# A change to a kernel

A Trainium2 kernel in raw Bass. Each change is traced through the code before it is run; then its result is given, and at the end why.

## The inputs

From the reference program:

~~~python
kernel_name = 'mk_adaln_d1_jaxref_r8_b07b06'
~~~

The reference program's inputs, by name, type and shape:

~~~text
L0_attn_x: float32 [4, 1024, 128]
L0_attn_A_log: float32 [128, 16]
L0_attn_B_param: float32 [128, 16]
L0_attn_C_param: float32 [128, 16]
L0_attn_log_dt: float32 [128]
L0_attn_in_w: float32 [256, 128]
L0_attn_in_b: float32 [256]
L0_attn_out_w: float32 [128, 128]
L0_attn_out_b: float32 [128]
L0_attn_ln_g: float32 [128]
L0_attn_ln_b: float32 [128]
L0_ffn_W_proj: float32 [128, 128]
L0_ffn_b_proj: float32 [128]
L0_ffn_W_gate: float32 [128, 8]
L0_ffn_W1: float32 [8, 128, 512]
L0_ffn_b1: float32 [8, 512]
L0_ffn_ln1_g: float32 [8, 512]
L0_ffn_ln1_b: float32 [8, 512]
L0_ffn_W2: float32 [8, 512, 128]
L0_ffn_b2: float32 [8, 128]
L0_ffn_ln_g: float32 [128]
L0_ffn_ln_b: float32 [128]
L0_c: float32 [4, 128]
L0_wmod: float32 [128, 768]
~~~

## The kernel

This version passes the check below. Parts that the changes do not touch are left out, as marked.

~~~python
import concourse.bass as bass
from concourse import mybir
from contextlib import ExitStack
FP32 = mybir.dt.float32
BF16 = mybir.dt.bfloat16
I32 = mybir.dt.int32
ALU = mybir.AluOpType
ACT = mybir.ActivationFunctionType
AX = mybir.AxisListType
P = 128
B, L, D = 4, 1024, 128
NS = 16
IC = L // P
NT = B * IC
HT = IC // 2
N = B * L
E, H = 8, 512
KC = H // P
CAPACITY = int(2.0 * N / E)
MAX_TILES = N // P + E - 1
QD = 32
JQ = P // QD
LN_EPS = 1e-5
LOG_LO = -18.420680743952367
PJ = D + E
HALVES = (slice(0, NT // 2), slice(NT // 2, NT))
OHC = 8
ACT_OHC = 2
RANGES = ((0, 24), (24, 8))
# ... lines 30 to 38 left out
class Steps:
    def __init__(self, eng, sem):
        self.eng, self.sem, self.base, self.n = eng, sem, 0, 0
    def mark(self, ins):
        ins.then_inc(self.sem, 1)
        self.n += 1
        return self.now()
    def now(self):
        return self.base + self.n
    def settle(self, upto=None):
        self.eng.wait_ge(self.sem, self.now() if upto is None else upto)
    def enter(self, i, per):
        self.start, self.per = self.base + self.n, per
        self.base, self.n = self.start + i * per, 0
    def leave(self, rounds):
        assert self.n == self.per, (self.n, self.per)
        self.base, self.n = self.start + rounds * self.per, 0
def adaln_program(nc, x, A_log, B_param, C_param, log_dt, in_w, in_b, out_w, out_b, ln_g, ln_b,
                  W_proj, b_proj, W_gate, W1, b1, ln1_g, ln1_b, W2, b2, f_ln_g, f_ln_b, c, wmod, out):
    k_pad = nc.dram_tensor("k_pad", [D, 2 * P], FP32, kind="Internal").ap()
    la_rows = nc.dram_tensor("la_rows", [D, NS], FP32, kind="Internal").ap()
    rows = nc.dram_tensor("rows", [N, 3 * D], FP32, kind="Internal").ap()
    out_rows = out.rearrange("b l d -> (b l) d")
    ctx = ExitStack()
    with ctx:
        def sb(name, shape, dt=FP32):
            return ctx.enter_context(nc.sbuf_tensor(name, shape, dt))
        def sem(name):
            return ctx.enter_context(nc.semaphore(name))
        X = sb("X", [P, B, IC, D])
        Hh = sb("Hh", [P, B, IC, D])
        U = sb("U", [P, IC, B, D])
        Z = sb("Z", [P, IC, B, D])
# ... lines 72 to 75 left out
        SBk = sb("SBk", [P, QD, JQ, IC * B])
        V = sb("V", [P, QD, P])
        Wst = sb("Wst", [P, (D + 1) * NS])
        XF = U[:, :, :, :].rearrange("p a b d -> p (a b) d")
        KN = BIG[:, 0:NS * P].rearrange("p (n l) -> p n l", n=NS)
        NR = sb("NR", [P, IC, D])
        NTt = sb("NTt", [P, IC, P])
        YT2 = V[:, 0:IC, :]
        YS = sb("YS", [P, 2, 4, P])
        St = sb("St", [P, IC, QD, B])
        Stmp = sb("Stmp", [P, QD, B])
# ... lines 87 to 99 left out
        AL = sb("AL", [P, NS])
        BP = sb("BP", [P, NS])
        CP = sb("CP", [P, NS])
        LD = sb("LD", [P, 1])
        EA = sb("EA", [P, NS])
        DT = sb("DT", [P, 1])
        LA32 = sb("LA32", [P, QD])
        CB32 = sb("CB32", [P, QD])
        LAT = sb("LAT", [P, QD])
        CBT = sb("CBT", [P, QD])
        AQ = sb("AQ", [P, QD])
# ... lines 111 to 118 left out
        lower = sb("lower", [P, P], BF16)
        onesb = sb("onesb", [P, P], BF16)
# ... lines 121 to 126 left out
        lngc = sb("lngc", [P, 1])
        lnbc = sb("lnbc", [P, 1])
# ... lines 129 to 132 left out
        WPG = sb("WPG", [P, PJ])
        WPB = sb("WPB", [P, B, PJ])
        row_in = sb("row_in", [P, 2 * D])
        in_bias = sb("in_bias", [1, 2 * D])
        outb = sb("outb", [P, D])
        row_pj = sb("row_pj", [3 * B, PJ])
# ... lines 139 to 145 stand in the diff
        b1r = sb("b1r", [QD, P])
        b1p = sb("b1p", [QD, 3, P], BF16)
        b2n = sb("b2n", [E, P])
        b2r = sb("b2r", [E, P])
        b2p = sb("b2p", [E, 3, P], BF16)
        BR = BIG[0:3, 2 * E * H:2 * E * H + (E * H + E * D) // 2].bitcast(BF16)
# ... lines 152 to 160 left out
        half = sb("half", [P, IC])
        flat_w = Wst[:, 0:D * NS]
        LG = flat_w[:, 0:NT * E].rearrange("p (t e) -> p t e", e=E)
        top = sb("top", [P, NT])
        flat_r = V[:, IC:IC + 12].rearrange("p g r -> p (g r)")
        RA = flat_r[:, 0:NT * E].rearrange("p (t e) -> p t e", e=E)
        def by_expert(slot, k):
            at = NT * E * (1 + slot) + RANGES[k][0] * E
            return flat_r[:, at:at + RANGES[k][1] * E].rearrange("p (e t) -> p e t", e=E)
        tot, inc, pos, sel = ([by_expert(slot, k) for k in range(2)] for slot in range(4))
        Mb = sb("Mb", [P, NT, E], BF16)
        erev = sb("erev", [P, E])
        k128 = sb("k128", [P, IC])
        seg = [sb(f"seg{k}", [P, E, n]) for k, (_, n) in enumerate(RANGES)]
        cmpk = flat_w[:, 1024:1024 + E * IC].rearrange("p (e i) -> p e i", e=E)
# ... lines 176 to 178 left out
        one8 = sb("one8", [P, E])
        place, drop, tilf, begin = (V[:, IC + 15, NT * q:NT * q + NT] for q in range(4))
        placei = sb("placei", [P, NT], I32)
        rowi = sb("rowi", [P, NT], I32)
        tili = sb("tili", [P, NT], I32)
        rowb = sb("rowb", [P, NT], BF16)
        rown = sb("rown", [P, RANGES[0][1]])
        tilb = sb("tilb", [P, NT], BF16)
        iota_b = sb("iota_b", [P, P], BF16)
        giota_b = sb("giota_b", [P, MAX_TILES], BF16)
        tiota_b = sb("tiota_b", [P, NT], BF16)
        giota = sb("giota", [P, MAX_TILES])
        flat_s = SBk[:].rearrange("p g j m -> p (g j m)")
        OR = flat_s[:, 0:NT * P // 2].bitcast(BF16).rearrange("p (t r) -> p t r", t=NT)
        OT = flat_s[:, NT * P // 2:NT * P // 2 + NT * 3 * MAX_TILES // 2].bitcast(BF16).rearrange(
            "p (t c g) -> p t c g", t=NT, c=3)
        gcmp = V[:, IC + 12:IC + 15].rearrange("p g r -> p (g r)")[:, 0:E * MAX_TILES].rearrange("p (e g) -> p e g", e=E)
# ... lines 196 to 208 left out
        FO = flat_w[:, NT * E:NT * E + RING * D].rearrange("p (u d) -> p u d", u=RING)
# ... lines 210 to 213 left out
        PS = ctx.enter_context(nc.psum_tensor("PS", [P, 8, 512], FP32))
        MODP = PS[:, 6:8, :].rearrange("p k (a m d) -> p (k a) m d", a=2, m=2)
        s_x = sem("x_loaded")
        s_ssm = sem("decay_params_loaded")
        s_bcp = sem("coefficients_loaded")
        s_c = sem("c_loaded")
# ... lines 220 to 225 stand in the diff
        s_iota = sem("iotas_ready")
        s_id = sem("identity_ready")
        s_one = sem("ones_ready")
        s_ec = sem("exp_c_ready")
        s_silu = sem("silu_c_ready")
        s_ea = sem("decay_exps_ready")
        s_la = sem("log_decay_ready")
        s_ke = sem("kernel_exps_ready")
        s_cb = sem("kernel_factors_ready")
# ... lines 235 to 243 left out
        s_sbz = sem("block_states_zeroed")
# ... lines 245 to 247 left out
        s_mod = sem("modulation_rows")
# ... lines 249 to 256 left out
        s_r1 = sem("small_products")
        s_wge = sem("router_weight_copied")
        s_sel = sem("bias_selectors_ready")
        s_r2 = sem("projection_bias_products")
        s_r2c = sem("projection_bias_copied")
        s_r2e = sem("projection_bias_ready")
# ... lines 263 to 269 stand in the diff
        s_rh = sem("modulated_rstds_ready")
        s_nb = sem("norm_shifts_ready")
        s_var1 = sem("hidden_variance_ready")
        s_rsd1 = sem("hidden_rstd_ready")
        s_n = sem("norm_rows_ready")
        s_tp = sem("rows_transposed")
# ... lines 276 to 285 left out
        s_yz = sem("gated_bank_ready")
# ... lines 287 to 329 left out
        def proj_banks(q):
            at = 2 if q in SPARE_BANK_UNITS else 6
            return PS[:, at:at + 2, :]
        def bc(ap, shape):
            return ap.to_broadcast(shape)
        def row_onehots(c):
            return nc.vector.tensor_tensor(OR[:, OHC * c:OHC * c + OHC], bc(iota_b[:].unsqueeze(1), [P, OHC, P]),
                                     bc(rowb[:, OHC * c:OHC * c + OHC].unsqueeze(2), [P, OHC, P]), ALU.is_equal)
        block = ctx.enter_context(nc.Block())
        @block.sync
        def _(sp):
# ... lines 341 to 347 stand in the diff
                                 (bpc[:], b_proj.rearrange("(d a) -> d a", a=1)),
                                 (row_pj[:, 0:D], bass.AP(tensor=b_proj.tensor, offset=0, ap=[[0, 3 * B], [1, D]]))):
                    sp.dma_start(dst, src).then_inc(s_w, 16)
                for b in range(1, B):
                    sp.dma_start(X[:, b], x[b].rearrange("(i p) d -> p i d", p=P)).then_inc(s_x, 16)
            sp.wait_ge(s_la, 1)
            sp.dma_start(la_rows, LA32[:, 0:NS]).then_inc(s_ld, 16)
            sp.wait_ge(s_ld, 16)
            sp.dma_start(Wst[:, 0:D * NS],
                         bass.AP(tensor=la_rows.tensor, offset=0, ap=[[0, P], [1, D * NS]])).then_inc(s_lb, 16)
            sp.wait_ge(s_kp, 1)
            sp.dma_start(k_pad, KP[:]).then_inc(s_kd, 16)
            for dst, src in ((gb1[:, 0, :], ln1_g.rearrange("e (k p) -> (e k) p", p=P)),
                             (gb1[:, 1, :], ln1_b.rearrange("e (k p) -> (e k) p", p=P)),
                             (b1n[:], b1.rearrange("e (k p) -> (e k) p", p=P)), (b2n[:], b2)):
                sp.dma_start(dst, src).then_inc(s_e, 16)
            for row, src in ((lngb[:, 0, :], f_ln_g), (lngb[:, 1, :], f_ln_b), (outb[:], out_b)):
                sp.dma_start(row, bass.AP(tensor=src.tensor, offset=0, ap=[[0, P], [1, D]])
                             ).then_inc(s_bc, 16)
            def toeplitz(k):
                for j in range(JQ):
                    src = bass.AP(tensor=k_pad.tensor, offset=(QD * j + 4 * k) * 2 * P,
                                  ap=[[1, P], [2 * P, 4], [1, P]])
                    sp.dma_start(T[:, SLOT[k], :, j, :], src).then_inc(s_t[k], 16)
            sp.wait_ge(s_kd, 16)
            for k in INSIDE[:TRING]:
                toeplitz(k)
            for k in range(TRING, 8):
                sp.wait_ge(s_in, TRING)
                toeplitz(k)
            sp.wait_ge(s_y, 8)
            sp.dma_start(W1s, W1.rearrange("e d h -> d e h")).then_inc(s_w12, 16)
            sp.dma_start(W2s, W2.rearrange("e (k q) d -> q e k d", q=P)).then_inc(s_w12, 16)
            sp.wait_ge(s_b3, 2)
            for q in range(3):
                sp.dma_start(BR1[q:q + 1].rearrange("p e h -> p (e h)"), b1p[:, q, :]).then_inc(s_br, 16)
                sp.dma_start(BR2[q:q + 1].rearrange("p e d -> p (e d)"), b2p[:, q, :]).then_inc(s_br, 16)
            sp.wait_ge(s_gl, 1)
            for b in range(B):
                sp.dma_start(rows[b * L:(b + 1) * L, 2 * D:3 * D].rearrange("(i p) d -> p i d", p=P),
                             bc(GL[:, b:b + 1, :], [P, IC, D])).then_inc(s_xf, 16)
            for b in range(B):
                for h in range(2):
                    q, i = 2 * b + h, HT * h
                    at = b * L + i * P
                    sp.wait_ge(s_x1b, q + 1)
                    sp.dma_start(rows[at:at + HT * P, D:2 * D].rearrange("(i p) d -> p i d", p=P),
                                 Hh[:, b, i:i + HT]).then_inc(s_xf, 16)
                    sp.dma_start(out[b, i * P:(i + HT) * P].rearrange("(i p) d -> p i d", p=P),
                                 Hh[:, b, i:i + HT]).then_inc(s_pre, 16)
                sp.wait_ge(s_pje, 2 * b + 2)
                sp.dma_start(rows[b * L:(b + 1) * L, 0:D].rearrange("(i p) d -> p i d", p=P),
                             XF[:, b * IC:(b + 1) * IC, :]).then_inc(s_xf, 16)
            sp.wait_ge(s_pre, 16 * 2 * B)
            for u in range(RING):
                sp.wait_ge(s_sc[u], 16 * (MAX_TILES // RING))
        @block.gpsimd
        def _(pool):
            g = nc.gpsimd
            step = Steps(pool, s_pool)
            def count_up(dst, n, base, per, channel):
                return g.iota(dst, pattern=[[per, n]], base=base, channel_multiplier=channel,
                              allow_small_or_imprecise_dtypes=True)
            step.mark(g.memset(ident[:], 0.0))
            step.mark(g.memset(onesb[:], 1.0))
            count_up(iota_d[:], P, P - 1, -1, 0)
            count_up(iota_d1[:], P, P, -1, 0)
            count_up(part[:], 1, 0, 0, 1)
            count_up(left[:], 1, P - 1, 0, -1).then_inc(s_iota, 1)
            step.settle()
            g.affine_select(out=ident[:], in_=ident[:], pattern=[[-1, P]], compare_op=ALU.not_equal, fill=1.0,
                            base=0, channel_multiplier=1).then_inc(s_id, 1)
            g.memset(half[:], -0.5)
            g.memset(Wst[:, D * NS:], 0.0)
            g.memset(one_row[:], 1.0)
            step.mark(g.memset(pick[:], 0.0))
            g.memset(row_in[:], 0.0)
# ... lines 425 to 430 stand in the diff
            def v_exponents(c):
                n = QD // 4
                g.tensor_tensor(V[:, c * n:c * n + n, :], bc(iota_d1[:].unsqueeze(1), [P, n, P]),
                                bc(LAT[:, c * n:c * n + n].unsqueeze(2), [P, n, P]), ALU.mult).then_inc(s_vl, 1)
            def rstd(w, h, ready, done, count):
                pool.wait_ge(ready, count)
# ... lines 437 to 445 stand in the diff
                rstd(1, 1 - h, s_vh, s_rh, q)
                rstd(0, 1 - h, s_vx, s_rx, q + 2)
            def kernel_factors(k):
                half_n = slice(8 * k, 8 * k + 8)
                step.mark(g.tensor_tensor(KN[:, half_n], KN[:, half_n],
                                          bc(CB32[:, half_n].unsqueeze(2), [P, 8, P]), ALU.mult))
# ... lines 452 to 455 left out
            pool.wait_ge(s_cb, 1)
# ... lines 457 to 464 left out
            for n in (4, 2):
                kernel_sum(n)
            step.settle()
            g.tensor_tensor(KP[:, 0:P], KN[:, 0], KN[:, 1], ALU.add).then_inc(s_kp, 1)
            for q in range(4, 2 * B - 1):
                norm_step(q, q % 2)
# ... lines 471 to 505 stand in the diff
            for b in range(B):
                g.tensor_tensor(Hh[:, b], Hh[:, b], bc(outb[:].unsqueeze(1), [P, IC, D]), ALU.add).then_inc(s_hb, 1)
            pool.wait_ge(s_gl, 1)
            for q in range(2 * B):
                if q >= 2:
# ... lines 511 to 513 left out
                if q < 2 * B - DVE_NORMS:
                    pool.wait_ge(s_rh, 2 * B + q + 1)
                    g.tensor_tensor(nb[:, q % 2, :], neg[:, q % 2, :], rs[:, 1, q % 2, :], ALU.mult).then_inc(s_nb, 1)
# ... lines 517 to 520 left out
                g.tensor_tensor(Hh[:, u, i:i + HT], X[:, u, i:i + HT], bc(GLB[:, u:u + 1, :], [P, HT, D]),
                                ALU.add).then_inc(s_x1b, 1)
            for n, half_t in enumerate(HALVES):
                pool.wait_ge(s_ot, n + 1)
                g.tensor_tensor(OT[:, half_t, 1, :], OT[:, half_t, 0, :],
                                bc(tiota_b[:, half_t].unsqueeze(2), [P, NT // 2, MAX_TILES]),
                                ALU.mult).then_inc(s_ott, 1)
# ... lines 528 to 555 left out
                if t > RING:
                    scatter(t - RING - 1)
        @block.scalar
        def _(act):
            a = nc.scalar
            with nc.allow_non_contiguous_dma("c transposed"):
# ... lines 562 to 585 stand in the diff
            a.copy(outwT[:], PS[:, 5, 0:D])
            a.copy(wprT, PS[:, 5, D:2 * D]).then_inc(s_etr, 1)
            act.wait_ge(s_rp, 1)
            a.copy(row_in[0:1, :], PS[0:1, 4, 0:2 * D]).then_inc(s_rc, 1)
            act.wait_ge(s_gp, 1)
            for m in range(2):
# ... lines 592 to 595 left out
            a.copy(row_pj[:, D:PJ], PS[0:3 * B, 5, 272:280]).then_inc(s_msc, 1)
            def tiles(buf, b, h):
                return buf[:, bass.ds(b, 1), HT * h:HT * h + HT, :].rearrange("p a i d -> p (a i) d")
            def normed(src, b, h, before, turned, clear):
# ... lines 600 to 603 left out
                for i in range(HT):
                    last = a.activation(NR[:, HT * h + i, :], tiles(src, b, h)[:, i, :], ACT.Identity,
# ... lines 606 to 610 left out
            def split_uz(b, h):
                act.wait_ge(s_uz, 2 * b + h + 1)
                src = PS[:, 2 + 2 * h:4 + 2 * h, :].rearrange("p k (a c) -> p (k a) c", a=2)
                a.copy(U[:, HT * h:HT * h + HT, bass.ds(b, 1), :].rearrange("p i a d -> p (i a) d"), src[:, :, 0:D])
                a.activation(Z[:, HT * h:HT * h + HT, bass.ds(b, 1), :].rearrange("p i a d -> p (i a) d"),
                             src[:, :, D:2 * D], ACT.Silu).then_inc(s_uze, 1)
            normed(Hh, 0, 0, 0, s_tp, False)
            act.wait_ge(s_lb, 16)
            a.activation(Wst[:, 0:D * NS], Wst[:, 0:D * NS], ACT.Exp,
# ... lines 620 to 633 left out
            a.copy(gb1T[:].rearrange("p m e k -> p (m e k)"), PS[:, 2, 0:2 * QD]).then_inc(s_etr, 1)
            act.wait_ge(s_r2, 1)
            a.copy(row_pb[:], PS[0:3 * B, 1, 0:PJ]).then_inc(s_r2c, 1)
            act.wait_ge(s_vl, 4)
            a.activation(V[:], V[:], ACT.Exp).then_inc(s_v, 1)
            act.wait_ge(s_sbz, B)
            def block_states(c2):
                act.wait_ge(s_st, c2 + 1)
                half_g = slice(16 * c2, 16 * c2 + 16)
                for j in (2, 3):
                    a.copy(SBk[QD * j:QD * j + QD, half_g, j, :].rearrange("p g (i b) -> p i g b", b=B),
                           St[QD * j:QD * j + QD, :, half_g]).then_inc(s_sbd[c2], 1)
            block_states(0)
            for k in range(8):
# ... lines 648 to 650 left out
                dst = YS[:, k % 2, :, P - 1:P]
                dst = bass.AP(tensor=dst.tensor, offset=dst.offset, ap=[*dst.ap[:-1], [-1, P]])
                a.copy(dst, PS[:, k, :].rearrange("p (g q) -> p g q", g=4)).then_inc(s_ys, 1)
# ... lines 654 to 661 left out
            def projected(q):
                act.wait_ge(s_pj, q + 1)
                src = proj_banks(q).rearrange("p k (a c) -> p (k a) c", a=2)
                a.copy(LG[:, HT * q:HT * q + HT, :], src[:, :, D:PJ]).then_inc(s_lg, 1)
                a.copy(XF[:, HT * q:HT * q + HT, :], src[:, :, 0:D]).then_inc(s_pje, 1)
# ... lines 667 to 671 left out
            for q in range(2 * B + LAG + 1):
# ... lines 673 to 675 left out
                if 0 <= n < 2 * B - DVE_NORMS:
                    normed(X, n // 2, n % 2, 2 * B, s_tp3, n >= 2)
# ... lines 678 to 685 left out
            for c4 in range(ACT_OHC):
                for t in range(OHC * c4, OHC * c4 + OHC):
                    last = a.activation(OR[:, t], iota_b[:], ACT.Square, bias=rown[:, t:t + 1])
                last.then_inc(s_far, 1)
            for c4 in range(ACT_OHC):
                act.wait_ge(s_far, c4 + 1)
                near = OR[:, OHC * c4:OHC * c4 + OHC]
                a.activation(near, near, ACT.Relu, bias=one8[:, 0:1], scale=-1.0).then_inc(s_oh, 1)
# ... lines 694 to 697 left out
            def copy_xt(t, u, first):
                act.wait_ge(s_xp, t + 1)
                if not first:
                    act.wait_ge(s_h, t - RING + 1)
                a.copy(XT[:, u, :], PS[:, 4, 0:P]).then_inc(s_xt, 1)
            def gelu(t, u, first):
                e = act.value_load(texpi[0:1, bass.ds(t, 1)], min_val=0, max_val=E - 1)
                act.wait_ge(s_hp, t + 1)
                if not first:
# ... lines 707 to 721 left out
            for t in range(MAX_TILES - RING, MAX_TILES):
                gelu(t, t % RING, False)
        @block.vector
        def _(dve):
            v = nc.vector
            step = Steps(dve, s_dve)
# ... lines 728 to 733 stand in the diff
            step.settle()
            step.mark(v.tensor_scalar(EA[:], EA[:], DT[:, 0:1], -1.0, ALU.mult, ALU.mult))
            step.settle()
            v.tensor_scalar(LA32[:, 0:NS], EA[:], LOG_LO, 0.0, ALU.max, ALU.min).then_inc(s_la, 1)
            dve.wait_ge(s_iota, 1)
            for m in range(2):
                last = v.tensor_scalar(below[:, m:m + 1], part[0:3 * B], B * (m + 1) - 0.5, -1.0, ALU.is_ge, ALU.mult)
            last.then_inc(s_bel, 1)
            dve.wait_ge(s_la, 1)
            v.transpose(LAT[:], LA32[:]).then_inc(s_la, 1)
            dve.wait_ge(s_ec, 1)
            step.mark(v.tensor_scalar(ecT[:], ecT[:], 1.0, None, ALU.add))
            step.settle()
# ... lines 747 to 758 stand in the diff
                c = 4 * w + 2 * h
                v.memset(tick[:, c:c + 1], 0.0)
                for i in range(HT):
                    last = v.bn_stats(st[:, w, h, i, :], src[:, i, :])
                return last
            def row_means(w, h):
# ... lines 765 to 769 left out
            def shifts(h):
                return v.scalar_tensor_tensor(nb[:, h, :], mv[:, 1, h, :, 0], -1.0, rs[:, 1, h, :],
                                              ALU.mult, ALU.mult)
            def modulate(b, h, first=False, last=False):
                q, o = 2 * b + h, 1 - h
                if not first:
                    step.settle()
# ... lines 777 to 782 stand in the diff
                for i in range(HT):
                    ins = v.scalar_tensor_tensor(dst[:, i, :], src[:, i, :], mv[:, 0, h, i, 0:1], ca1,
                                                 ALU.subtract, ALU.mult)
                scaled = step.mark(ins)
                if not last:
                    step.settle(sums_x)
                    row_means(0, o).then_inc(s_vx, 1)
                if not first:
                    dve.wait_ge(s_rh, q)
                    shifts(o).then_inc(s_nb, 1)
                dve.wait_ge(s_rx, q + 1)
                step.settle(scaled)
                for i in range(HT):
                    ins = v.scalar_tensor_tensor(dst[:, i, :], dst[:, i, :], rs[:, 0, h, i:i + 1], sa,
                                                 ALU.mult, ALU.add)
# ... lines 798 to 803 stand in the diff
                    step.settle()
# ... lines 805 to 815 stand in the diff
            with nc.vector.Fori(1, B) as b:
                step.enter(b - 1, 8)
                modulate(b - 1, 1)
                modulate(b, 0)
                step.leave(B - 1)
            modulate(B - 1, 1, last=True)
# ... lines 822 to 826 left out
            step.mark(v.tensor_copy(shift3[:].rearrange("p (m b) -> p m b", b=B),
                                    bc(misc[:, 0:B].unsqueeze(1), [P, 3, B])))
            step.mark(v.tensor_scalar(scale1[:], misc[:, B:2 * B], 1.0, None, ALU.add))
            step.mark(v.tensor_copy(WPG[:, 0:D], wpr[:]))
            step.mark(v.tensor_copy(WPG[:, D:PJ], misc[:, 2 * B:2 * B + E]))
            step.settle()
            for b in range(B):
                last = v.tensor_scalar(WPB[:, b, :], WPG[:], scale1[:, b:b + 1], None, ALU.mult)
            last.then_inc(s_wge, 1)
            dve.wait_ge(s_me, 1)
            for m in range(2):
                step.mark(v.scalar_tensor_tensor(GT, MOD[:, m], -1.0, MOD[:, m], ALU.mult, ALU.max))
                step.mark(v.tensor_scalar(GT2, MOD[:, m], 0.0, 2.0, ALU.is_ge, ALU.mult))
# ... lines 840 to 843 left out
                step.mark(v.tensor_tensor(MOD[:, m], GT, GT2, ALU.mult))
                step.settle()
            dve.wait_ge(s_bc, 48)
            v.tensor_tensor(GL[:], MOD[:, 1], bc(lngb[:, 0:1, :], [P, B, D]), ALU.mult)
            v.tensor_tensor(GLB[:], MOD[:, 1], bc(lngb[:, 1:2, :], [P, B, D]), ALU.mult).then_inc(s_gl, 1)
# ... lines 849 to 861 left out
            for c2 in range(2):
                dve.wait_ge(s_sin, c2 + 1)
                half_g = slice(16 * c2, 16 * c2 + 16)
                sin = PS[:, 6 + c2, :].rearrange("p (g i b) -> p i g b", i=IC, b=B)
                S, decay, tmp = St[:, :, half_g], bc(AQ[:, half_g].unsqueeze(2), [P, 16, B]), Stmp[:, half_g]
                step.mark(v.tensor_copy(S[:, 1], sin[:, 0]))
                step.settle()
                for i in range(1, IC - 1):
                    step.mark(v.tensor_tensor(tmp, S[:, i], decay, ALU.mult))
# ... lines 871 to 874 left out
                v.tensor_tensor(S, S, bc(CBT[:, half_g].unsqueeze(2).unsqueeze(3), [P, 16, IC, B]),
                                ALU.mult).then_inc(s_st, 1)
                dve.wait_ge(s_st, c2 + 1)
                if c2 == 0:
                    dve.wait_ge(s_sbz, B)
                for j in (0, 1):
                    v.tensor_copy(SBk[QD * j:QD * j + QD, half_g, j, :].rearrange("p g (i b) -> p i g b", b=B),
                                  St[QD * j:QD * j + QD, :, half_g]).then_inc(s_sbd[c2], 1)
                if c2 == 0:
                    dve.wait_ge(s_r2c, 1)
                    step.mark(v.tensor_tensor(row_pb[:], row_pb[:], row_pj[:], ALU.add))
                    step.settle()
                    three_parts(row_pb[:], part_pb[:], part_pb[:]).then_inc(s_r2e, 1)
            for k in range(8):
# ... lines 889 to 897 stand in the diff
                xb = X[:, b, HT * h:HT * h + HT, :]
                ps = PS[:, 2 + h, :].rearrange("p (i d) -> p i d", d=D)
                step.mark(v.tensor_scalar(ps, ps, 10.0, -10.0, ALU.min, ALU.max))
                step.settle()
                step.mark(v.tensor_tensor(ps, ps, bc(MOD[:, 0, b:b + 1, :], [P, HT, D]), ALU.mult))
                step.settle()
# ... lines 904 to 912 left out
                v.tensor_scalar(neg[:, h, :], mv[:, 1, h, :, 0], -1.0, None, ALU.mult)
                v.tensor_scalar(ve[:, 1, h, :], mv[:, 1, h, :, 1], LN_EPS, None, ALU.add).then_inc(s_vh, 1)
            def normed_here(q):
# ... lines 916 to 918 left out
                for i in range(HT):
                    last = v.tensor_scalar(NR[:, HT * h + i, :], X[:, q // 2, HT * h + i, :],
                                           mv[:, 1, h, i, 0:1], rs[:, 1, h, i:i + 1], ALU.subtract, ALU.mult)
# ... lines 922 to 924 left out
            def assign(k):
# ... lines 926 to 928 left out
                step.mark(v.tensor_reduce(top[:, rng], LG[:, rng], AX.X, ALU.max))
                step.settle()
                step.mark(v.tensor_tensor(RA[:, rng], LG[:, rng], bc(top[:, rng].unsqueeze(2), wide), ALU.is_equal))
                step.settle()
                step.mark(v.tensor_tensor(RA[:, rng], RA[:, rng], bc(erev[:].unsqueeze(1), wide), ALU.mult))
                step.settle()
                step.mark(v.tensor_reduce(top[:, rng], RA[:, rng], AX.X, ALU.max))
                step.settle()
                v.tensor_tensor(Mb[:, rng], bc(erev[:].unsqueeze(1), wide), bc(top[:, rng].unsqueeze(2), wide),
# ... lines 938 to 940 left out
            def running_counts(k):
# ... lines 942 to 950 left out
                step.mark(v.tensor_tensor_scan(flat(inc[k]), flat(seg[k][:]), flat(tot[k]), 0.0, ALU.mult, ALU.add))
                step.settle()
            def places(k):
# ... lines 954 to 960 left out
                step.mark(v.tensor_tensor(sel[k], pos[k], Mb[:, rng].rearrange("p t e -> p e t"), ALU.mult))
                step.settle()
                step.mark(v.tensor_reduce(place[:, rng], sel[k].rearrange("p e t -> p t e"), AX.X, ALU.add))
                step.settle()
                step.mark(v.tensor_copy(placei[:, rng], place[:, rng]))
                step.mark(v.tensor_scalar(drop[:, rng], place[:, rng], float(CAPACITY), float(2 * NT),
                                          ALU.is_ge, ALU.mult))
# ... lines 968 to 971 left out
                if k == 0:
                    v.tensor_scalar(rown[:, rng], rowi[:, rng], -1.0, None, ALU.mult).then_inc(s_rown, 1)
# ... lines 974 to 986 left out
            step.mark(v.tensor_tensor(cmpk, bc(nte[:].unsqueeze(2), [P, E, IC]), bc(k128[:].unsqueeze(1), [P, E, IC]),
                                      ALU.is_gt))
            step.settle()
            step.mark(v.tensor_reduce(nte[:], cmpk, AX.X, ALU.add))
            step.settle()
            step.mark(v.tensor_tensor_scan(tend[:], one8[:], nte[:], 0.0, ALU.mult, ALU.add))
# ... lines 993 to 995 left out
            step.mark(v.tensor_tensor(RA, Mb[:], bc(tbeg[:].unsqueeze(1), [P, NT, E]), ALU.mult))
            places(1)
            step.mark(v.tensor_reduce(begin, RA, AX.X, ALU.add))
# ... lines 999 to 1003 left out
            wide = [P, NT // 2, MAX_TILES]
            for half_t in HALVES:
                v.tensor_tensor(OT[:, half_t, 0, :], bc(giota_b[:].unsqueeze(1), wide),
                                bc(tilb[:, half_t].unsqueeze(2), wide), ALU.is_equal).then_inc(s_ot, 1)
            dve.wait_ge(s_row, 2)
            for c4 in range(ACT_OHC + 1, NT // OHC):
# ... lines 1010 to 1013 left out
            step.mark(v.tensor_scalar(idg, idf[:, 1, :], float(P), None, ALU.mult))
            step.mark(v.tensor_scalar(ids, idf[:, 0, :], -float(2 * N), float(2 * N), ALU.mult, ALU.add))
# ... lines 1016 to 1022 left out
            step.mark(v.tensor_tensor(gcmp, bc(giota[:].unsqueeze(1), [P, E, MAX_TILES]),
                                      bc(tend[:].unsqueeze(2), [P, E, MAX_TILES]), ALU.is_ge))
            step.settle()
            step.mark(v.tensor_reduce(texp[:, 1:1 + MAX_TILES], gcmp.rearrange("p e g -> p g e"), AX.X, ALU.add))
# ... lines 1027 to 1033 left out
            def expert_step(t, k, rounds=None):
# ... lines 1035 to 1048 left out
                if not static or 1 <= t <= MAX_TILES:
# ... lines 1050 to 1052 left out
                    v.tensor_scalar(NH[:, w, :], PS[:, w, :], mv1[:, w, 0, 0:1], rs1[:, w, 0:1],
                                    ALU.subtract, ALU.mult).then_inc(s_nh, 1)
                token = XG[:, (k - RING - 1) % XRING]
                if final:
                    if rounds is not None:
                        dve.wait_ge(s_sc[w], 16 * rounds)
                    v.scalar_tensor_tensor(FO[:, w, :], PS[:, 5 + w, 0:D], mv1[:, w, 1, 0:1], token[:, 2 * D:3 * D],
                                           ALU.subtract, ALU.mult).then_inc(s_fo, 1)
# ... lines 1061 to 1066 left out
                if final:
                    dve.wait_ge(s_rsd1, t)
                    dve.wait_ge(s_fo, t - RING)
                    v.scalar_tensor_tensor(FO[:, w, :], FO[:, w, :], rs1[:, w, 1:2], token[:, D:2 * D],
                                           ALU.mult, ALU.add).then_inc(s_f, 1)
# ... lines 1072 to 1089 left out
        def _(pe):
            m = nc.tensor
            def fill(bank, rows, n):
# ... lines 1093 to 1095 left out
            pe.wait_ge(s_one, 1)
# ... lines 1097 to 1099 left out
            for b in range(B):
                m.matmul(MODP[:, b].rearrange("p m d -> p (m d)"), bc(scT[:, b:b + 1], [P, P]), wmf[:, 0:2 * D],
                         start=True, stop=False, skip_group_check=True)
                m.matmul(MODP[:, b, 1, :], ones3[0:1, :], ones3[0:1, :], start=False, stop=True,
                         skip_group_check=True).then_inc(s_mod, 1)
# ... lines 1105 to 1107 left out
            for k, col in enumerate((2, 5)):
                for b in range(B):
                    last = m.matmul(PS[:, 2 + k, b * D:b * D + D], bc(scT[:, b:b + 1], [P, P]), wm[:, col, :],
                                    start=True, stop=True)
            last.then_inc(s_gp, 1)
            pe.wait_ge(s_w, 80)
# ... lines 1114 to 1120 stand in the diff
            pe.wait_ge(s_etr, 1)
            m.matmul(PS[:, 5, 256:260], wm[:, 3, :], scT[:], start=True, stop=True)
            m.matmul(PS[:, 5, 260:264], wm[:, 4, :], scT[:], start=True, stop=True)
            m.matmul(PS[:, 5, 264:272], wprT, wgt[:], start=True, stop=True)
            m.matmul(PS[0:3 * B, 5, 272:280], bc(bpc[:], [P, 3 * B]), wgt[:], start=True, stop=True).then_inc(s_r1, 1)
            def rows_turn(h, q):
# ... lines 1127 to 1130 left out
            def in_products(h, q, clear):
                if clear:
                    pe.wait_ge(s_uze, q - 1)
                for k in range(2):
                    m.matmul(PS[:, 2 + 2 * h + k, :].rearrange("p (a c) -> p a c", a=2), pick[:],
                             bc(row_in[:].unsqueeze(1), [P, 2, 2 * D]), start=True, stop=False, skip_group_check=True)
                pe.wait_ge(s_nt, q + 1)
                for i in range(HT):
# ... lines 1139 to 1145 stand in the diff
            pe.wait_ge(s_inw, 1)
            pe.wait_ge(s_rc, 1)
            for h in range(2):
                rows_turn(h, h)
                in_products(h, h, False)
            with nc.tensor.Fori(1, B) as b:
# ... lines 1152 to 1156 left out
            m.matmul(PS[0:3 * B, 1, 0:PJ], shift3[:], WPG[:], start=True,
                     stop=True).then_inc(s_r2, 1)
            pe.wait_ge(s_uze, 2 * B - 1)
            m.transpose(PS[:, 2, 0:QD], gb1[:, 0, :], ident[0:QD, 0:QD])
            m.transpose(PS[:, 2, QD:2 * QD], gb1[:, 1, :], ident[0:QD, 0:QD]).then_inc(s_ptr, 1)
            def inside(k):
                pe.wait_ge(s_t[k], 16 * JQ)
                for g in range(4 * k, 4 * k + 4):
                    for j in range(JQ):
                        last = m.matmul(PS[QD * j:QD * j + QD, k, g % 4 * P:g % 4 * P + P], Um[:, :, QD * j + g],
# ... lines 1167 to 1171 left out
            for g in range(QD):
                for j in range(JQ):
                    d = QD * j + g
                    last = m.matmul(PS[QD * j:QD * j + QD, 6 + g // 16, g % 16 * QD:g % 16 * QD + QD],
                                    Wst[:, d * NS:d * NS + QD], Um[:, :, d], start=True, stop=True,
# ... lines 1177 to 1180 left out
            def between(k):
                if k % 4 == 0:
                    pe.wait_ge(s_sbd[k // 4], JQ)
                for g in range(4 * k, 4 * k + 4):
                    last = m.matmul(PS[:, k, g % 4 * P:g % 4 * P + P], SBk[:, g].rearrange("p j m -> p (j m)"),
# ... lines 1186 to 1229 left out
                last.then_inc(s_tp3, 1)
            def project(q):
                b = q // 2
                if q in SPARE_BANK_UNITS:
                    pe.wait_ge(s_x1, 2 * B)
                same = [p for p in range(q) if (p in SPARE_BANK_UNITS) == (q in SPARE_BANK_UNITS)]
# ... lines 1236 to 1242 stand in the diff
                for i in range(HT):
                    dst = proj_banks(q)[:, i // 2, i % 2 * 256:i % 2 * 256 + PJ]
                    last = m.matmul(dst, NTt[:, HT * (q % 2) + i, :], WPB[:, b, :], start=False, stop=True,
                                    skip_group_check=True)
                last.then_inc(s_pj, 1)
            def counts(k):
                a, n = RANGES[k]
                if k == 0:
                    pe.wait_ge(s_one, 2)
# ... lines 1252 to 1255 left out
                m.matmul(PS[:, 2 * k, 0:n * E], lower[:], mb, start=True, stop=True)
                m.matmul(PS[:, 2 * k + 1, 0:n * E], onesb[:], mb, start=True, stop=True).then_inc(s_cnt, 1)
            pe.wait_ge(s_yz, 1)
            fill(0, SBk[:, 0:QD // B].rearrange("p g j m -> p (g j m)")[:, 0:512], 2)
            pe.wait_ge(s_yz, 8)
            gated_turn(0)
            pe.wait_ge(s_r2e, 1)
            pe.wait_ge(s_sel, 1)
            for q in range(2 * B + LAG + 1):
# ... lines 1265 to 1269 left out
                if n == 0:
                    fill(6, MOD[:, 0].rearrange("p b d -> p (b d)"), 3)
# ... lines 1272 to 1281 left out
            fill(4, spare, 2)
            counts(1)
            fill(4, spare, 8)
            for t in range(NT):
                if t % (NT // 2) == 0:
                    pe.wait_ge(s_otp, t // (NT // 2) + 1)
                    pe.wait_ge(s_ott, t // (NT // 2) + 1)
# ... lines 1289 to 1292 left out
                last = m.matmul(PS[:, 5, 0:3 * MAX_TILES], OR[:, t, :], OT[:, t].rearrange("p c g -> p (c g)"),
                                start=(t == 0), stop=(t == NT - 1))
            last.then_inc(s_ids, 1)
            fill(4, spare, 6)
# ... lines 1297 to 1314 left out
            def down(t, u, e, first):
                dst = PS[:, 5 + u, 0:D]
                if not first:
                    pe.wait_ge(s_fo, t - RING + 1)
                for k in range(KC):
                    pe.wait_ge(s_a, KC * t + k + 1)
                    m.matmul(dst, AT[:, u, k, :], W2s[:, bass.ds(e, 1), k, :].rearrange("p a d -> p (a d)"),
                             start=(k == 0), stop=False)
                m.matmul(dst, ones3[:], BR2[:, bass.ds(e, 1), :].rearrange("p a d -> p (a d)"),
# ... lines 1324 to 1378 left out
~~~

## The check

Each version is built for the chip and then run in the instruction-level simulator with its race detector on. The run must end, and the outputs must be finite and agree with the reference within bounds. A version can fail by a data race, a semaphore race, a deadlock, NaN or inf, wrong values, a read of memory that it has not written, or a refusal by the build. The simulator fills memory that was never written with NaN and refuses most reads of bytes that still belong to an earlier tile.

## Change 1, to the kernel above

~~~diff
--- before.py
+++ after.py
@@ -139,7 +139,7 @@
         row_pb = sb("row_pb", [3 * B, PJ])
         part_pb = sb("part_pb", [3 * B, PJ], BF16)
         below = sb("below", [3 * B, 2])
-        rowsel = sb("rowsel", [3 * B, B, P], BF16)
+        rowsel = sb("rowsel", [3 * B, B], BF16)
         gb1 = sb("gb1", [QD, 2, P])
         gb1T = sb("gb1T", [P, 2, E, KC])
         b1n = sb("b1n", [QD, P])
@@ -220,6 +220,7 @@
         s_wm = sem("wmod_loaded")
         s_w0 = sem("in_weights_loaded")
         s_w1 = sem("in_vectors_loaded")
+        s_lnw = sem("norm_gain_loaded")
         s_w = sem("mixer_weights_loaded")
         s_e = sem("expert_vectors_loaded")
         s_bc = sem("final_norm_rows_loaded")
@@ -263,7 +264,7 @@
         s_gl = sem("final_gates_ready")
         s_b3 = sem("bias_parts_ready")
         s_br = sem("bias_parts_in_rows")
-        s_x0 = sem("first_batch_row_loaded")
+        s_x0 = [sem(f"first_batch_row_loaded{h}") for h in range(2)]
         s_vx = sem("input_variances_ready")
         s_rx = sem("input_rstds_ready")
         s_vh = sem("modulated_variances_ready")
@@ -341,7 +342,10 @@
             with nc.allow_non_contiguous_dma("small vectors"):
                 for dst, src in ((AL[:], A_log), (LD[:], log_dt.rearrange("(d a) -> d a", a=1))):
                     sp.dma_start(dst, src).then_inc(s_ssm, 16)
-                sp.dma_start(X[:, 0], x[0].rearrange("(i p) d -> p i d", p=P)).then_inc(s_x0, 16)
+                for h in range(2):
+                    i = HT * h
+                    sp.dma_start(X[:, 0, i:i + HT],
+                                 x[0, i * P:(i + HT) * P].rearrange("(i p) d -> p i d", p=P)).then_inc(s_x0[h], 16)
                 for dst, src in ((BP[:], B_param), (CP[:], C_param)):
                     sp.dma_start(dst, src).then_inc(s_bcp, 16)
                 for dst, src in ((outw, out_w), (wpr[:], W_proj), (wgt[:], W_gate),
@@ -425,6 +429,28 @@
             step.settle()
             g.memset(pick[0:1], 1.0)
             g.memset(ones3[:], 1.0).then_inc(s_one, 1)
+            count_up(iota_b[:], P, 0, 1, 0)
+            count_up(giota_b[:], MAX_TILES, 0, 1, 0)
+            count_up(tiota_b[:], NT, 0, 1, 0)
+            count_up(erev[:], E, E, -1, 0)
+            count_up(k128[:], IC, 0, P, 0)
+            count_up(giota[:], MAX_TILES, 0, 1, 0)
+            g.memset(one8[:], 1.0)
+            step.mark(g.memset(rowsel[:], 0.0))
+            for k in range(2):
+                step.mark(g.memset(seg[k][:], 1.0))
+            step.settle()
+            for n in range(3):
+                last = g.affine_select(out=rowsel[:], in_=rowsel[:], pattern=[[-1, B]],
+                                       compare_op=ALU.not_equal, fill=1.0, base=-B * n, channel_multiplier=1)
+                if n < 2:
+                    step.mark(last)
+                    step.settle()
+            last.then_inc(s_sel, 1)
+            for k in range(2):
+                g.memset(seg[k][:, :, 0:1], 0.0)
+            g.affine_select(out=lower[:], in_=onesb[:], pattern=[[1, P]], compare_op=ALU.is_gt, fill=0.0,
+                            base=0, channel_multiplier=-1).then_inc(s_one, 1)
             pool.wait_ge(s_iota, 1)
             pool.wait_ge(s_one, 1)
             pool.wait_ge(s_la, 2)
@@ -437,9 +463,6 @@
                 step.mark(g.tensor_scalar(ve[:, w, h, :], mv[:, w, h, :, 1], LN_EPS, None, ALU.add))
                 step.settle()
                 g.tensor_tensor(rs[:, w, h, :], ve[:, w, h, :], half[:, 0:HT], ALU.pow).then_inc(done, 1)
-            def zero_states(q):
-                n = QD // B
-                g.memset(SBk[:, n * q:n * q + n].rearrange("p g j m -> p (g j m)"), 0.0).then_inc(s_sbz, 1)
             def norm_step(q, h):
                 if q > 2:
                     pool.wait_ge(s_n, q - 2)
@@ -471,35 +494,9 @@
                 v_exponents(q - 4)
             pool.wait_ge(s_n, 5)
             rstd(1, 0, s_vh, s_rh, 2 * B - 1)
-            zero_states(0)
-            zero_states(1)
             pool.wait_ge(s_n, 6)
             rstd(1, 1, s_vh, s_rh, 2 * B)
             v_exponents(3)
-            zero_states(2)
-            zero_states(3)
-            count_up(iota_b[:], P, 0, 1, 0)
-            count_up(giota_b[:], MAX_TILES, 0, 1, 0)
-            count_up(tiota_b[:], NT, 0, 1, 0)
-            count_up(erev[:], E, E, -1, 0)
-            count_up(k128[:], IC, 0, P, 0)
-            count_up(giota[:], MAX_TILES, 0, 1, 0)
-            g.memset(one8[:], 1.0)
-            step.mark(g.memset(rowsel[:], 0.0))
-            for k in range(2):
-                step.mark(g.memset(seg[k][:], 1.0))
-            step.settle()
-            for n in range(3):
-                last = g.affine_select(out=rowsel[:], in_=rowsel[:], pattern=[[-1, B], [0, P]],
-                                       compare_op=ALU.not_equal, fill=1.0, base=-B * n, channel_multiplier=1)
-                if n < 2:
-                    step.mark(last)
-                    step.settle()
-            last.then_inc(s_sel, 1)
-            for k in range(2):
-                g.memset(seg[k][:, :, 0:1], 0.0)
-            g.affine_select(out=lower[:], in_=onesb[:], pattern=[[1, P]], compare_op=ALU.is_gt, fill=0.0,
-                            base=0, channel_multiplier=-1).then_inc(s_one, 1)
             pool.wait_ge(s_n, 2 * B)
             pool.wait_ge(s_bc, 48)
             pool.wait_ge(s_sbd[1], JQ)
@@ -562,24 +559,25 @@
                 act.dma_start(cT[:], c.rearrange("b d -> d b")).then_inc(s_c, 16)
             act.dma_start(wm, wmod.rearrange("k (m d) -> k m d", m=6)).then_inc(s_wm, 16)
             act.dma_start(inw, in_w.rearrange("(a p) d -> p a d", p=P)).then_inc(s_w0, 16)
-            with nc.allow_non_contiguous_dma("small vectors"):
-                for dst, src in ((lngc[:], ln_g.rearrange("(d a) -> d a", a=1)),
-                                 (lnbc[:], ln_b.rearrange("(d a) -> d a", a=1)),
-                                 (in_bias[:], in_b.rearrange("(a e) -> a e", a=1))):
-                    act.dma_start(dst, src).then_inc(s_w1, 16)
             act.wait_ge(s_ssm, 32)
             a.activation(EA[:], AL[:], ACT.Exp)
             a.activation(DT[:], LD[:], ACT.Exp).then_inc(s_ea, 1)
             act.wait_ge(s_c, 16)
             a.activation(ecT[:], cT[:], ACT.Exp, scale=-1.0).then_inc(s_ec, 1)
+            with nc.allow_non_contiguous_dma("small vectors"):
+                act.dma_start(lngc[:], ln_g.rearrange("(d a) -> d a", a=1)).then_inc(s_lnw, 16)
             act.wait_ge(s_la, 2)
             act.wait_ge(s_iota, 1)
             for n in range(NS):
                 last = a.activation(KN[:, n], iota_d[:], ACT.Exp, scale=LA32[:, n:n + 1])
             last.then_inc(s_ke, 1)
+            with nc.allow_non_contiguous_dma("small vectors"):
+                for dst, src in ((lnbc[:], ln_b.rearrange("(d a) -> d a", a=1)),
+                                 (in_bias[:], in_b.rearrange("(a e) -> a e", a=1))):
+                    act.dma_start(dst, src).then_inc(s_w1, 16)
             a.activation(AQ[:], LAT[:], ACT.Exp, scale=float(P)).then_inc(s_aq, 1)
             act.wait_ge(s_iwt, 1)
-            act.wait_ge(s_w1, 48)
+            act.wait_ge(s_lnw, 16)
             a.copy(inwT[:], PS[:, 0, 0:2 * D]).then_inc(s_iwc, 1)
             a.activation(inwG[:], PS[:, 0, 0:2 * D], ACT.Copy, scale=lngc[:, 0:1]).then_inc(s_inw, 1)
             act.wait_ge(s_ptr, 1)
@@ -728,6 +726,9 @@
             v.memset(LA32[:], 0.0)
             v.memset(CB32[:], 0.0)
             step.mark(v.memset(KP[:, P:2 * P], 0.0))
+            for q in range(B):
+                n = QD // B
+                v.memset(SBk[:, n * q:n * q + n].rearrange("p g j m -> p (g j m)"), 0.0).then_inc(s_sbz, 1)
             dve.wait_ge(s_ssm, 32)
             dve.wait_ge(s_ea, 1)
             step.mark(v.tensor_scalar(DT[:], DT[:], 1e-4, 1.0, ALU.max, ALU.min))
@@ -747,12 +748,6 @@
             step.mark(v.reciprocal(ecT[:], ecT[:]))
             step.settle()
             v.tensor_tensor(scT[:], cT[:], ecT[:], ALU.mult).then_inc(s_silu, 1)
-            dve.wait_ge(s_bcp, 32)
-            step.mark(v.tensor_scalar(CP[:], CP[:], DT[:, 0:1], None, ALU.mult))
-            step.settle()
-            step.mark(v.tensor_tensor(CB32[:, 0:NS], CP[:], BP[:], ALU.mult))
-            step.settle()
-            v.transpose(CBT[:], CB32[:]).then_inc(s_cb, 1)
             def tiles(buf, b, h):
                 return buf[:, bass.ds(b, 1), HT * h:HT * h + HT, :].rearrange("p a i d -> p (a i) d")
             def row_stats(src, w, h):
@@ -777,6 +772,9 @@
                     row_means(1, o).then_inc(s_vh, 1)
                 if not last:
                     sums_x = step.mark(row_stats(tiles(X, b + h, o), 0, o))
+                if first:
+                    coefficients()
+                    dve.wait_ge(s_mod, B // 2)
                 src, dst = tiles(X, b, h), tiles(Hh, b, h)
                 ca1, sa = mod_row(b, 1), mod_row(b, 0)
                 dve.wait_ge(s_vx, q + 1)
@@ -798,6 +796,13 @@
                 shifted = step.mark(ins)
                 step.settle(shifted)
                 step.mark(row_stats(dst, 1, h))
+            def coefficients():
+                dve.wait_ge(s_bcp, 32)
+                step.mark(v.tensor_scalar(CP[:], CP[:], DT[:, 0:1], None, ALU.mult))
+                step.settle()
+                step.mark(v.tensor_tensor(CB32[:, 0:NS], CP[:], BP[:], ALU.mult))
+                step.settle()
+                v.transpose(CBT[:], CB32[:]).then_inc(s_cb, 1)
             def three_parts(row, part_row, tmp):
                 for m in range(2):
                     step.mark(v.tensor_copy(tmp, row))
@@ -805,11 +810,11 @@
                     step.mark(v.scalar_tensor_tensor(row, tmp, below[:, m:m + 1], row, ALU.mult, ALU.add))
                     step.settle()
                 return v.tensor_copy(part_row, row)
-            dve.wait_ge(s_x0, 16)
+            dve.wait_ge(s_x0[0], 16)
             step.mark(row_stats(tiles(X, 0, 0), 0, 0))
             step.settle()
             row_means(0, 0).then_inc(s_vx, 1)
-            dve.wait_ge(s_mod, B // 2)
+            dve.wait_ge(s_x0[1], 16)
             modulate(0, 0, first=True)
             dve.wait_ge(s_x, 16 * (B - 1))
             dve.wait_ge(s_mod, B)
@@ -889,9 +894,7 @@
                 dve.wait_ge(s_yt, k + 1)
                 zk = Z[:].rearrange("p i b (j g) -> p g j (i b)", g=QD)[:, 4 * k:4 * k + 4]
                 src = PS[:, k, :].rearrange("p (g j m) -> p g j m", g=4, j=JQ)
-                for g4 in range(4):
-                    last = v.tensor_tensor(zk[:, g4], src[:, g4], zk[:, g4], ALU.mult)
-                last.then_inc(s_yz, 1)
+                v.tensor_tensor(zk, src, zk, ALU.mult).then_inc(s_yz, 1)
             def mixer_step(q, shift_earlier=True):
                 b, h = q // 2, q % 2
                 dve.wait_ge(s_op, q + 1)
@@ -1114,7 +1117,7 @@
             m.transpose(PS[:, 5, 0:D], outw, ident[:])
             m.transpose(PS[:, 5, D:2 * D], wpr[:], ident[:]).then_inc(s_ptr, 1)
             pe.wait_ge(s_iwc, 1)
-            pe.wait_ge(s_w1, 48)
+            pe.wait_ge(s_w1, 32)
             m.matmul(PS[0:3, 4, 0:2 * D], bc(lnbc[:], [P, 3]), inwT[:], start=True, stop=False, skip_group_check=True)
             m.matmul(PS[0:3, 4, 0:2 * D], one_row[:], in_bias[:], start=False, stop=True,
                      skip_group_check=True).then_inc(s_rp, 1)
@@ -1139,7 +1142,7 @@
                     dst = PS[:, 2 + 2 * h + i // 2, i % 2 * 256:i % 2 * 256 + 256]
                     last = m.matmul(dst, NTt[:, HT * h + i, :], inwG[:], start=False, stop=True, skip_group_check=True)
                 last.then_inc(s_uz, 1)
-            pe.wait_ge(s_x0, 16)
+            pe.wait_ge(s_x0[0], 16)
             fill(1, X[:, 0, 0:HT].rearrange("p i d -> p (i d)"), 2)
             pe.wait_ge(s_me, 1)
             pe.wait_ge(s_msc, 1)
@@ -1236,7 +1239,8 @@
                 if same:
                     pe.wait_ge(s_pje, same[-1] + 1)
                 for k in range(2):
-                    m.matmul(proj_banks(q)[:, k, :].rearrange("p (a c) -> p a c", a=2)[:, :, 0:PJ], rowsel[:, b, :],
+                    m.matmul(proj_banks(q)[:, k, :].rearrange("p (a c) -> p a c", a=2)[:, :, 0:PJ],
+                             bc(rowsel[:, b:b + 1], [3 * B, P]),
                              bc(part_pb[:].unsqueeze(1), [3 * B, 2, PJ]), start=True, stop=False,
                              skip_group_check=True)
                 pe.wait_ge(s_nt3, q + 1)
~~~

### Trace

1. The hunks in order.
- `rowsel` shrinks from [12, 4, 128] to [12, 4] in BF16.
- A semaphore `s_lnw` is added and `s_x0` becomes a list of two.
- SP loads `X[:, 0]` as two halves.
- Pool: iotas, `one8`, `rowsel`, `seg`, `lower` and their increments move before its first cross-engine waits. `zero_states` and its four calls go.
- ACT: the `lngc` load moves later, onto `s_lnw`. `lnbc` and `in_bias` move after the `KN` exponentials, and ACT waits `s_lnw` 16.
- DVE: it zeroes `SBk` at its start, `coefficients()` moves into the first `modulate` with the `s_mod` wait, and the waits on `s_x0` split.
- DVE gating: four `tensor_tensor` become one over `zk`, `src`.
- PE: `s_w1` 48 becomes 32, `s_x0` becomes `s_x0[0]`, and `project` broadcasts a column of `rowsel`.

2. `rowsel` values. Does the one-dimensional select give the same selector? The pattern `[[-1, B]]` with `base=-B * n, channel_multiplier=1` evaluates p - b - 4n. For n = 0, ones land at p = b; for n = 1 at p = b + 4; for n = 2 at p = b + 8. Row 5 gets its one at b = 1, and row 11 at b = 3. Every old copy along P was identical, so `bc(rowsel[:, b:b + 1], [3 * B, P])` reproduces it: K = 12 and 128 columns with step 0. Column b = 1 starts 2 bytes in, which is element aligned for BF16. The Trainium skill on TensorE puts fast weight load's column step range at -1,023 to 1,024, so 0 is inside. The moving operand stays [12, 2, 136] on 12 partitions. The operand is legal.

3. `rowsel` ordering. The memset is marked, then two `seg` memsets, then `step.settle()`. Selects n = 0 and 1 are each marked and settled, and the third increments `s_sel`. PE has `pe.wait_ge(s_sel, 1)` before its projection loop. Closed.

4. Rest of the Pool block. `seg[k]` is set to 1.0 and settled before its first column is zeroed. `lower` reads `onesb`, whose memset was marked before the first `step.settle()`. All targets are separate `sb` buffers, not views of `BIG` or `V`. Readers come later than before relative to these writes, and every Pool increment that formerly followed the block still follows it. Pool's `Steps` count is absolute and built as the code is traced, so moved marks only shift the numbers; the sum of marks is unchanged.

5. Can `s_one` now be met by the wrong increment? Pool increments it at `ones3` and at `lower`, and the second may arrive before PE's `pe.wait_ge(s_one, 1)` is evaluated. Both increments are on Pool instructions, and the Trainium skill gives GpSimd's queue as strict FIFO, though its cores do not act as a barrier for data. An instruction completes only when all eight cores are done with it, and each core takes the instructions in order, so the second cannot complete first. A wait for 1 is therefore satisfied only once `ones3` is done. `counts(0)` needs 2, which requires both. Several increments on one engine with a wait for a lower value is also how `s_mod` is used. No ambiguity remains.

6. The halves of `X[:, 0]`. h = 0 covers i = 0..3 and x rows 0..511; h = 1 covers i = 4..7 and rows 512..1023. Each has its own semaphore reaching 16. DVE waits `s_x0[0]` before `row_stats(tiles(X, 0, 0), 0, 0)`. It waits `s_x0[1]` before `modulate(0, 0, first=True)`, whose `row_stats(tiles(X, 0, 1), 0, 1)` reads half 1. PE's `fill` reads `X[:, 0, 0:HT]`, exactly half 0. Later readers on Pool and ACT are behind DVE's results. Covered.

7. ACT loads. `lngc` is read by `a.activation(inwG...)` after `act.wait_ge(s_lnw, 16)`. `lnbc` and `in_bias` add 32 to `s_w1`, and PE waits 32 before both matmuls that read them. Waiting for the full 32 means both transfers have landed. Could issuing them late deadlock? ACT reaches them after `s_ssm`, `s_c`, `s_la` 2 and `s_iota`, which come from DMA, DVE and Pool; none needs PE's `s_rp`. DVE's `s_la` needs `s_ea`, issued by ACT earlier. The chain is acyclic.

8. `SBk` zeroing on DVE. n = 8, so q = 0..3 covers g = 0..31 with `s_sbz` at 4. ACT waits `s_sbz` 4 before `block_states(0)`, and DVE waits it before its own copies. PE's `between` waits `s_sbd[k // 4]` 4, made of two ACT and two DVE increments, both behind the zeroing. The views on `flat_s` (`OR`, `OT`) come much later. Does an early weight view such as `wm`, `inw` or `outw` lie in `SBk`? Their definitions are left out, so the printed lines show no overlap and the point stays an unseen risk. The memsets carry no mark, so the `Steps` numbers are untouched.

9. `coefficients()` in `modulate`. It is defined before the call. In the first call, `sums_x` is an absolute value taken before two further marks, and `step.settle(sums_x)` still covers the statistics. `CP` scaling is settled before the product, and the product before the transpose; `DT` was settled much earlier, and the `CB32` memset precedes the marked `KP` memset, which has been settled. In `Fori`, `first` is False, so 8 marks per round stay 8.

10. Can `s_cb` deadlock? Pool waits `s_cb` 1 at a point whose order against `rstd(0, 0, ...)` is partly hidden. Before `s_cb`, DVE now waits only `s_x0[0]`, `s_x0[1]` and `s_bcp` 32, beyond its own steps, all loads with no dependence on Pool. The first Pool-dependent wait, `dve.wait_ge(s_rx, 1)`, comes after `coefficients()`. Whichever order Pool takes, `s_cb` arrives.

11. `s_mod`. DVE now waits 2 after `coefficients()` and before the subtract and multiply that use `ca1`. Batches 0 and 1 of `MODP` fill bank 6 and batches 2 and 3 bank 7, so DVE reads bank 6 with both its groups finished, as PE writes bank 7. `row_stats` does not touch `MODP`. No bank conflict arises.

12. The merged gating. `zk` is [P, 4, 4, 32] with element steps 1, 32 and 128: `(i b)` merges because i steps 512 and b steps 128 in `Z`. `src` is [P, 4, 4, 32] with steps 128, 32, 1. Is that within the instruction? The Trainium skill on DVE operands describes a tensor-tensor layout of three 3-D patterns, and the SBUF page counts dims apart from the channel count. Three free dims fit, as with the `CBT` multiply over [P, 16, IC, B]. One input is PSUM and one SBUF, the in-place operand has the identical pattern, and the write is to SBUF. Trip k = 0 writes g 0..3, k = 4 g 16..19, k = 7 g 28..31, with one `s_yz` each; the totals of 1 and 8 still hold.

13. Space and semaphores. SBUF shrinks by nearly 1 KiB per partition. Two semaphores are added to a list that in the printed lines is under the 256 on the core, of which some are reserved.

14. Weighing. No printed line gives a fault. The riskiest new access is DVE's early write of `SBk`, ordered with its readers by `act.wait_ge(s_sbz, B)` and the `s_sbd` waits; hidden views are the residual doubt. Next is the moved `s_cb`, closed by its place before the `s_rx` wait. The forecast is a pass.

Verdict before the run: it passes the check (chance of passing: 83 in 100).

### Result

The version passed the check. It also gave the right result on a Trainium2 chip.

## Why change 1 passed

A near version failed with a semaphore race:

~~~text
SemaphoreRace: DVE (I-1593) waits for semaphore $157 first_batch_row_loaded >= 16, which can be met by SP (I-54) (incremented it to 16) and also by SP (I-55) (incremented it to 32): on hardware the wait may pass after either.
~~~

From that version to this one (the hunks that bear on the fault; 4 others are left out):

~~~diff
--- before.py
+++ after.py
@@ -264,5 +265,5 @@
         s_b3 = sem("bias_parts_ready")
         s_br = sem("bias_parts_in_rows")
-        s_x0 = sem("first_batch_row_loaded")
+        s_x0 = [sem(f"first_batch_row_loaded{h}") for h in range(2)]
         s_vx = sem("input_variances_ready")
         s_rx = sem("input_rstds_ready")
@@ -345,5 +346,5 @@
                     i = HT * h
                     sp.dma_start(X[:, 0, i:i + HT],
-                                 x[0, i * P:(i + HT) * P].rearrange("(i p) d -> p i d", p=P)).then_inc(s_x0, 16)
+                                 x[0, i * P:(i + HT) * P].rearrange("(i p) d -> p i d", p=P)).then_inc(s_x0[h], 16)
                 for dst, src in ((BP[:], B_param), (CP[:], C_param)):
                     sp.dma_start(dst, src).then_inc(s_bcp, 16)
@@ -810,9 +811,9 @@
                     step.settle()
                 return v.tensor_copy(part_row, row)
-            dve.wait_ge(s_x0, 16)
+            dve.wait_ge(s_x0[0], 16)
             step.mark(row_stats(tiles(X, 0, 0), 0, 0))
             step.settle()
             row_means(0, 0).then_inc(s_vx, 1)
-            dve.wait_ge(s_x0, 32)
+            dve.wait_ge(s_x0[1], 16)
             modulate(0, 0, first=True)
             dve.wait_ge(s_x, 16 * (B - 1))
@@ -1142,5 +1143,5 @@
                     last = m.matmul(dst, NTt[:, HT * h + i, :], inwG[:], start=False, stop=True, skip_group_check=True)
                 last.then_inc(s_uz, 1)
-            pe.wait_ge(s_x0, 16)
+            pe.wait_ge(s_x0[0], 16)
             fill(1, X[:, 0, 0:HT].rearrange("p i d -> p (i d)"), 2)
             pe.wait_ge(s_me, 1)
~~~

The easiest break was splitting the load of `X[:, 0]` into two DMAs while a reader waits for the first alone. Each posts 16. The Trainium skill's DMA page says a DMA's engines finish independently and that two DMAs in flight on one semaphore can fill each other's count, so 16 does not say which half landed.

Here `.then_inc(s_x0[h], 16)` gives each half its own semaphore. `dve.wait_ge(s_x0[0], 16)` guards `row_stats(tiles(X, 0, 0), 0, 0)`; `dve.wait_ge(s_x0[1], 16)` stands before `modulate(0, 0, first=True)`, whose `row_stats` reads half 1. PE's `fill` reads only half 0, behind `s_x0[0]`.

The near version had `then_inc(s_x0, 16)` on both loads and `dve.wait_ge(s_x0, 16)` before the first statistics. The message names that semaphore, SP I-54 reaching 16 and SP I-55 reaching 32, and DVE I-1593 waiting for 16. The message does not name PE's `pe.wait_ge(s_x0, 16)`. The rule comes from the message and the skill page. With one DMA in the kernel before change 1, 16 was the full count. The near version on a chip: not run.

`s_w1` is a different case: its waits were for the full 48 of three DMAs before change 1, and PE's is for the full 32 of two now. What the near version had there is not printed.

The trace in hindsight. The forecast was right. Step 6 decided it: "Each has its own semaphore reaching 16", with each reader matched to its half. It did not spell out the race of a shared count, and step 14 ranked the `SBk` zeroing as riskier.

Step 10 is false where it says "The first Pool-dependent wait, `dve.wait_ge(s_rx, 1)`": `dve.wait_ge(s_iota, 1)` comes earlier and is met by Pool. Its list of what DVE waits for before `s_cb` is also short: `dve.wait_ge(s_ea, 1)` and `dve.wait_ge(s_ec, 1)` are met by ACT, which posts both behind waits on loads alone. Pool posts `s_iota` before any printed wait on another engine, so the absence of a cycle stands.

Step 8 left open, on left-out definitions, whether a view such as `wm`, `inw` or `outw` lies in `SBk`; the simulator's race detector and the correct chip result show no harm from this.

To carry over. When a change splits one DMA into several so that a reader can start on the first part, check that no wait for a partial total sits on a semaphore shared by DMAs in flight; each separately awaited part needs its own semaphore, unless the increments that its wait does not count are ordered after that wait or after the increments it counts.
